# A change to a kernel

A Trainium2 kernel in raw Bass for eight cores. Each change is traced through the code before it is run; then its result is given, and at the end why.

## The inputs

From the reference program:

~~~python
kernel_name = 'mk_sandwich_d1_jaxref_1024_826f98'
def setup_inputs(seed: int = 0):
    np.random.seed(seed)
    _w = jnp.asarray
    def _L0_attn_setup():
        import math
        import jax, jax.numpy as jnp
        import numpy as np
        N_HEAD = 16
        STEP_DIM = 4
        def _make_mask(T):
            m = jnp.tril(jnp.ones((T, T), dtype=jnp.float32))
            cols = jnp.arange(T)
            keep_col = cols % STEP_DIM != STEP_DIM - 1
            return m * keep_col[None, :].astype(jnp.float32)
        key = jax.random.key(seed)
        ks = jax.random.split(key, 9)
        B, T, C = (2, 2048, 1024)
        s = 1.0 / math.sqrt(C)
        return {'x': jax.random.normal(ks[0], (B, T, C), dtype=jnp.float32), 'Wq': jax.random.normal(ks[1], (C, C), dtype=jnp.float32) * s, 'bq': jnp.zeros((C,), dtype=jnp.float32), 'Wk': jax.random.normal(ks[2], (C, C), dtype=jnp.float32) * s, 'bk': jnp.zeros((C,), dtype=jnp.float32), 'Wv': jax.random.normal(ks[3], (C, C), dtype=jnp.float32) * s, 'bv': jnp.zeros((C,), dtype=jnp.float32), 'Wp': jax.random.normal(ks[4], (C, C), dtype=jnp.float32) * s, 'bp': jnp.zeros((C,), dtype=jnp.float32)}
    _L0_attn_in = _L0_attn_setup()
    def _L0_ffn_setup():
        import jax, jax.numpy as jnp
        import numpy as np
        NUM_OPS, B, T, D = (8, 8, 512, 1024)
        key = jax.random.key(seed)
        k1, k2, k3, k4 = jax.random.split(key, 4)
        x = jax.random.normal(k1, (B, T, D), dtype=jnp.float32)
        W = jax.random.normal(k2, (NUM_OPS, D, D), dtype=jnp.float32) * 0.02
        b = jnp.zeros((NUM_OPS, D), dtype=jnp.float32)
        logits = 0.001 * jax.random.normal(k3, (NUM_OPS,), dtype=jnp.float32)
        u = jax.random.uniform(k4, (NUM_OPS,), dtype=jnp.float32, minval=1e-06, maxval=1.0 - 1e-06)
        return {'x': x, 'W': W, 'b': b, 'logits': logits, 'u': u}
    _L0_ffn_in = _L0_ffn_setup()
    _d = {
        "L0_attn_x": _L0_attn_in["x"],
        "L0_attn_Wq": _L0_attn_in["Wq"],
        "L0_attn_bq": _L0_attn_in["bq"],
        "L0_attn_Wk": _L0_attn_in["Wk"],
        "L0_attn_bk": _L0_attn_in["bk"],
        "L0_attn_Wv": _L0_attn_in["Wv"],
        "L0_attn_bv": _L0_attn_in["bv"],
        "L0_attn_Wp": _L0_attn_in["Wp"],
        "L0_attn_bp": _L0_attn_in["bp"],
        "L0_ffn_W": _L0_ffn_in["W"],
        "L0_ffn_b": _L0_ffn_in["b"],
        "L0_ffn_logits": _L0_ffn_in["logits"],
        "L0_ffn_u": _L0_ffn_in["u"],
    }
    _x0 = _d["L0_attn_x"]
    _d["L0_attn_x"] = jax.random.normal(jax.random.fold_in(jax.random.key(seed), 1), (4, 4096, 1024), dtype=_x0.dtype)
    del _x0
    return _d
~~~

## The kernel

This version passes the check below. Parts that the changes do not touch are left out, as marked.

~~~python
import numpy as np
import ml_dtypes
import concourse.bass as bass
import concourse.mybir as mybir
from concourse.bass_utils import run_bass_kernel_spmd
from concourse.bass_core_rust import IndirectOffsetOnAxis
F32 = mybir.dt.float32
BF16 = mybir.dt.bfloat16
I32 = mybir.dt.int32
AF = mybir.ActivationFunctionType
ALU = mybir.AluOpType
AX = mybir.AxisListType
B, T, C, H, D = 4, 4096, 1024, 16, 64
KT = 3072
TQ = 2048
NT = 4
EPS = 1e-5
SBUF_LOW = 2176
SBUF_HIGH = 229368
LOG8 = float(np.log(8.0))
BAND = 86
N0 = [0, 84, 170, 256, 340, 426]
DIAG = [[0], [1], [2, 5], [3, 4]]
def host_masks(r):
    m = np.zeros((128, 6, BAND), dtype=np.float32)
    for j in range(6):
        key = 128 * j + np.arange(128)
        pos = 4 * (key // 3) + key % 3
        query = 2 * (N0[j] + np.arange(BAND)) + r
        m[:, j, :] = pos[:, None] <= query[None, :]
    return np.ascontiguousarray(m.reshape(128, 6 * BAND))
def steps_of(t):
    full = [[(c, 0, 512, 0)] for c in range(6 * t)]
    diag = []
    for js in DIAG:
        off, parts = 0, []
        for j in js:
            parts.append((6 * t + j, N0[j], 512 - N0[j], off))
            off += 512 - N0[j]
        diag.append(parts)
    return full + diag
STEPS = []
FIRST, LAST = [], []
for _t in range(NT):
    for _hp in range(8):
        FIRST.append(len(STEPS) // 2)
        STEPS += [(8 * _t + _hp, parts) for parts in steps_of(_t)]
        LAST.append(len(STEPS) // 2 - 1)
NP = len(STEPS) // 2
BASE = [FIRST[8 * t] for t in range(NT)]
COUNT = [LAST[8 * t + 7] + 1 - FIRST[8 * t] for t in range(NT)]
def masked(s):
    k, parts = STEPS[s]
    return parts[0][0] >= 6 * (k // 8)
def unit_us(u):
    return {"K": 1.32, "Q": 1.73, "V": 1.73, "N": 0.4, "C": 0.2, "O": 1.73, "F": 1.73}[u[0]]
def proj_units(n):
    q = [("Q", n, e) for e in range(8)]
    k0, k1 = [[("K", g, e) for e in range(8)] for g in (2 * n, 2 * n + 1)]
    v0, v1 = [[("V", g, sc, eh) for sc in range(3) for eh in range(2)] for g in (2 * n, 2 * n + 1)]
    k0 = k0[:3] + [("N", "Q", n, 0)] + k0[3:6] + [("N", "Q", n, 1)] + k0[6:]
    v0 = v0[:3] + [("N", "K", 2 * n, 0)] + v0[3:5] + [("N", "K", 2 * n, 1)] + v0[5:]
    v1 = v1[:2] + [("N", "K", 2 * n + 1, 0)] + v1[2:4] + [("N", "K", 2 * n + 1, 1)] + v1[4:] + [("C", n)]
    return q + k0 + v0 + k1 + v1
def lead_units():
    t = [("T", i) for i in range(10)]
    k0, k1 = [[("K", g, e) for e in range(8)] for g in (0, 1)]
    q = [("Q", 0, e) for e in range(8)]
    v0, v1 = [[("V", g, sc, eh) for sc in range(3) for eh in range(2)] for g in (0, 1)]
    nk, nq = [("N", "K", g, h) for g in range(2) for h in range(2)], [("N", "Q", 0, h) for h in range(2)]
    out = t[:3] + k0[:6] + t[3:4] + k0[6:] + t[4:6] + k1[:5] + nk[:1] + k1[5:] + nk[1:2]
    out += v0[:1] + t[6:7] + v0[1:2] + nk[2:3] + v0[2:3] + t[7:8] + v0[3:4] + nk[3:] + v0[4:5] + t[8:9] + v0[5:] + t[9:]
    out += q + v1[:1] + nq[:1] + v1[1:3] + nq[1:] + v1[3:5] + [("C", 0)] + v1[5:]
    return out
def post_units():
    o = [[("O", s, eh) for eh in range(2)] for s in range(16)]
    f = [[("F", s, eh) for eh in range(2)] for s in range(16)]
    mid = o[0] + o[1]
    for s in range(2, 12):
        mid += o[s] + f[s - 2]
    mid += f[10] + f[11]
    end = o[12] + o[13] + o[14] + f[12] + o[15] + f[13] + f[14] + f[15]
    return mid, end
def spread(units, first, count):
    total = sum(unit_us(u) for u in units)
    out, done = {}, 0.0
    for u in units:
        n = 8 if u[0] in "KQVOF" else 1
        for c in range(n):
            here = out.setdefault(first + int(count * done / total), [])
            if here and here[-1][0] == u:
                here[-1] = (u, here[-1][1], c + 1)
            else:
                here.append((u, c, c + 1))
            done += unit_us(u) / n
    return out
def whole(u):
    return (u, 0, 8 if u[0] in "KQVOF" else 1)
def step_us(s):
    return sum(w for _, _, w, _ in STEPS[s][1]) / 512
def clock(fills):
    begin, end, now = [], {}, 0.0
    for m in range(NP):
        begin.append(now)
        wide = step_us(2 * m) + step_us(2 * m + 1)
        pe = 0.2 + 0.22 * wide
        for u, c0, c1 in fills.get(m, []):
            pe += unit_us(u) * (c1 - c0) / whole(u)[2]
            end[u] = now + pe
        pe += 0.1 + 0.44 * wide
        now += max(pe, 0.2 + 1.07 * wide)
    begin.append(now)
    return begin, end
def token_tiles():
    def kv(g):
        return [("kv", 384 * g + 128 * i, g % 2, 128 * i) for i in range(3)]
    def qt(n):
        return [("q", 512 * n + 128 * i, 2, 128 * i) for i in range(4)]
    out = kv(0) + kv(1) + qt(0)
    for n in range(1, 4):
        out += qt(n) + kv(2 * n) + kv(2 * n + 1)
    return out
TILES = token_tiles()
Q_TILE = [6, 10, 20, 30]
KV_TILE = [0, 3, 14, 17, 24, 27, 34, 37]
def make_order():
    ln = {i: [6.0, 8.7, 11.4, 24.0, 26.7, 29.4, 40.0, 42.7, 45.4, 48.1][i] for i in range(10)}
    come = {("K", 0, 0): 17.0, ("K", 0, 4): 25.0, ("V", 0, 0, 0): 44.0, ("Q", 0, 0): 57.0}
    lead, end, now = lead_units(), {}, 0.0
    for u in lead:
        if u[0] == "T":
            now = max(now, ln[u[1]] + 4.3)
        now = max(now, come.get(u, 0.0))
        now += 0.8 if u[0] == "T" else unit_us(u)
        end[u] = now
    lead_us = now + 1.0
    ln = {i: x - lead_us for i, x in ln.items()}
    end = {u: x - lead_us for u, x in end.items()}
    fills = {}
    for t in range(3):
        fills.update(spread(proj_units(t + 1), BASE[t], COUNT[t] * 0.94))
    mid, last = post_units()
    fills.update(spread(mid, BASE[3] + 1, COUNT[3] * 0.98))
    begin, fill_end = clock(fills)
    end.update(fill_end)
    end.update({u: begin[NP] + 17.0 + 2 * i for i, u in enumerate(last)})
    start = [begin[BASE[t]] for t in range(NT)] + [begin[NP]]
    ln.update({10 + i: end["Q", 0, 7] - 2.0 + 4.0 * i for i in range(4)})
    ln.update({14 + i: end["V", 1, 1, 1] + 5.0 + 4.0 * i for i in range(6)})
    for t in (0, 1):
        q_free, kv_free = end["Q", t + 1, 7], end["V", 2 * t + 2, 2, 1]
        ln.update({Q_TILE[t + 2] + i: max(q_free - 4.0, ln[Q_TILE[t + 2] - 1] + 4.0) + 4.2 * i for i in range(4)})
        ln.update({KV_TILE[2 * t + 4] + i: max(kv_free - 4.0, ln[KV_TILE[2 * t + 4] - 1] + 4.0) + 4.2 * i for i in range(3)})
        ln.update({KV_TILE[2 * t + 5] + i: start[t + 1] - 2.0 + 5.0 * i for i in range(3)})
    pe, dve, act, pool, sp = [], [], [], [], []
    for i, u in enumerate(lead):
        if u[0] == "T":
            pe.append((-200.0 + i, "turnin", u[1]))
        else:
            pe.append((-200.0 + i, "unit", whole(u)))
    for m in range(NP):
        pe.append((m, "qk", m))
        for i, u in enumerate(fills.get(m, [])):
            pe.append((m + 0.1 + 0.01 * i, "unit", u))
        pe.append((m + 1.5, "pv", m))
    for i, u in enumerate(last):
        pe.append((NP + 2.0 + i, "unit", whole(u)))
    squared = z_free = f_free = -200.0
    for u, x in end.items():
        if u[0] == "T":
            act.append((x + 0.1, "feature", u[1]))
        elif u[0] in "KQ":
            by_act = (u[1] // 2 if u[0] == "K" else u[1]) < 3
            (act if by_act else dve).append((x + 0.1, "evict", u))
        elif u[0] == "V":
            dve.append((x + 0.1, "evict", u))
        elif u[0] == "N":
            e4 = end[u[1], u[2], 4 * u[3] + 3]
            dve.append((max(e4 + 1.0, squared + 0.4), "square", u))
            squared = x
            dve.append((x + 0.1, "norm", u))
            if u[1:] in (("K", 3, 1), ("K", 5, 1), ("K", 7, 1), ("Q", 0, 1)):
                dve.append((x + 0.6, "bound", u[2] // 2))
        elif u[0] == "C":
            dve.append((x + 0.1, "cmax", u[1]))
            act.append((x + 0.6, "croot", u[1]))
            dve.append((x + 1.4, "negc", u[1]))
        elif u[0] == "O":
            late = 1.0 if x < start[4] else 0.4
            x = max(x, z_free)
            dve.append((x + 0.2, "zadd", u[1:]))
            if u[2] == 1:
                z_free = x + 1.2 + 5.6 * late
                dve.append((x + 1.2, "zstat", u[1]))
                act.append((x + 1.2 + 4.0 * late, "zroot", u[1]))
                dve.append((x + 1.2 + 5.5 * late, "x1", u[1]))
                act.append((x + 1.2 + 10.0 * late, "x1root", u[1]))
                dve.append((x + 1.2 + 11.5 * late, "ln3", u[1]))
                sp.append((x + 1.2 + 12.5 * late, "turn", u[1]))
        elif u[0] == "F":
            late = 1.0 if x < start[4] else 0.4
            x = max(x, f_free)
            dve.append((x + 0.2, "fadd", u[1:]))
            if u[2] == 1:
                f_free = x + 1.2 + 6.1 * late
                dve.append((x + 1.2, "fstat", u[1]))
                act.append((x + 1.2 + 4.0 * late, "froot", u[1]))
                dve.append((x + 1.2 + 6.0 * late, "final", u[1]))
                sp.append((x + 1.2 + 9.0 * late, "store", u[1]))
                if u[1] + 4 < 16:
                    sp.append((x + 1.2 + 12.0 * late, "resid", u[1] + 4))
    for s in range(4):
        sp.append((start[3] - 1.0 + 0.01 * s, "resid", s))
    for i in range(40):
        x = ln[i]
        dve.append((x, "stats", i))
        if i < 10:
            act.append((x + 2.0, "rstd", i))
            dve.append((x + 3.3, "apply", i))
        else:
            act.append((x + 2.4, "rstd", i))
            dve.append((x + 4.3, "apply", i))
            sp.append((x + 5.3, "feature", i))
            if i + 3 < 40:
                sp.append((x + 5.4, "token", i + 3))
    sp.append((-400.0, "consts", 0))
    for i in range(10):
        sp.append((-399.0 + i, "token", i))
    sp.append((-396.5, "consts", 1))
    for i in range(3):
        sp.append((-250.0 + i, "token", 10 + i))
    dve.append((-400.0, "fixed", 0))
    act.append((-400.0, "warm", 0))
    act.append((ln[9] + 3.0, "gumbel", 0))
    dve.append((ln[9] + 12.0, "select", 0))
    dve.append((ln[39] + 4.4, "ones", 0))
    for m in range(NP):
        for a in range(2):
# ... lines 239 to 256 left out
PE_Q, DVE_Q, ACT_Q, POOL_Q, SP_Q = make_order()
def numbers(queue, *kinds):
    out = {}
    for _, kind, key in queue:
        if kind in kinds:
            out[key] = len(out) + 1
    return out
UNITS = [part[0] for _, kind, part in PE_Q if kind == "unit" and part[1] == 0]
UNIT_N = {u: i + 1 for i, u in enumerate(UNITS)}
EVD_N = numbers(DVE_Q, "evict")
EVA_N = numbers(ACT_Q, "evict")
SQ_N = numbers(DVE_Q, "square")
SQUARES = list(SQ_N)
NORM_N = numbers(DVE_Q, "norm")
MASK_N = numbers(POOL_Q, "mask")
ZADD_N = numbers(DVE_Q, "zadd")
FADD_N = numbers(DVE_Q, "fadd")
def build_nc():
    nc = bass.Bass("TRN2", target_bir_lowering=False, dynamic_dma_scratch_size=2048)
    xq_d = nc.dram_tensor("xq", [TQ, C], F32, kind="ExternalInput").ap()
    xkv_d = nc.dram_tensor("xkv", [KT, C], F32, kind="ExternalInput").ap()
    wq_d = nc.dram_tensor("wq", [C, C], F32, kind="ExternalInput").ap()
    wk_d = nc.dram_tensor("wk", [C, C], F32, kind="ExternalInput").ap()
    wv_d = nc.dram_tensor("wv", [C, C], F32, kind="ExternalInput").ap()
    wp_d = nc.dram_tensor("wp", [C, C], F32, kind="ExternalInput").ap()
    bq_d = nc.dram_tensor("bq", [128, 8], F32, kind="ExternalInput").ap()
    bk_d = nc.dram_tensor("bk", [128, 8], F32, kind="ExternalInput").ap()
    bv_d = nc.dram_tensor("bv", [1, C], F32, kind="ExternalInput").ap()
    bp_d = nc.dram_tensor("bp", [1, C], F32, kind="ExternalInput").ap()
    wf_d = nc.dram_tensor("wf", [8 * C, C], F32, kind="ExternalInput").ap()
    bf_d = nc.dram_tensor("bf", [8, C], F32, kind="ExternalInput").ap()
    lu_d = nc.dram_tensor("lu", [1, 16], F32, kind="ExternalInput").ap()
    mk_d = nc.dram_tensor("mk", [128, 6 * BAND], F32, kind="ExternalInput").ap()
    out_d = nc.dram_tensor("out", [TQ, C], F32, kind="ExternalOutput").ap()
    zscr_d = nc.dram_tensor("zscr", [32, C], F32, kind="Internal").ap()
# ... lines 292 to 306 left out
    def sb(name, shape, dt):
        size = int(np.prod(shape[1:])) * (2 if dt == BF16 else 4)
        place[name] = top[0]
        top[0] += (size + 31) // 32 * 32
        assert top[0] <= SBUF_HIGH
        return nc.alloc_sbuf_tensor_at(name, shape, dt, offset=place[name])
    def over(name, shape, dt, home, skip=0):
        return nc.alloc_sbuf_tensor_at(name, shape, dt, offset=place[home] + skip)
    Ksb = sb("Ksb", [128, 8, 8, 384], BF16)
    Vsb = sb("Vsb", [128, 24, 1040], BF16)
    QY = sb("QY", [128, NT, 8, 512], BF16)
    wkb = sb("wkb", [128, 8, C], BF16)
    wqb = sb("wqb", [128, 8, C], BF16)
    wvb = sb("wvb", [128, 8, C], BF16)
# ... lines 321 to 356 left out
    wpb = over("wpb", [128, 8, C], BF16, "wqb")
    wfb = over("wfb", [128, 8, C], BF16, "wkb")
    bpb = over("bpb", [128, C], F32, "wvb")
    bfb = over("bfb", [128, C], F32, "wvb", 4096)
# ... lines 361 to 366 left out
    sps = [nc.alloc_psum_tensor(f"sps{i}", [128, 2, 512], F32) for i in range(2)]
    yab = nc.alloc_psum_tensor("yab", [128, 1024], F32)
    pj = [nc.alloc_psum_tensor(f"pj{i}", [128, 512], F32) for i in range(2)]
    def sem(name):
        return nc.alloc_semaphore(name=name)
    s_lead = [sem(f"s_lead{i}") for i in range(10)]
    s_tok = [sem(f"s_tok{i}") for i in range(3)]
    s_turnin = sem("s_turnin")
    s_feat = sem("s_feat")
    s_cbf = sem("s_cbf")
    s_const = sem("s_const")
    s_lu = sem("s_lu")
    s_bv = sem("s_bv")
    s_w = {(n, h): sem(f"s_{n}{h}") for n in ("wk", "wq", "wv", "wp") for h in range(2)}
    s_mk = sem("s_mk")
    s_wf = [sem(f"s_wf{c}") for c in range(8)]
    s_bf = sem("s_bf")
    s_bp = sem("s_bp")
    s_fm = [sem(f"s_fm{i}") for i in range(2)]
    s_fixed = sem("s_fixed")
    s_gum = sem("s_gum")
    s_warm = sem("s_warm")
    s_sel = sem("s_sel")
    s_bn = sem("s_bn")
    s_stat = sem("s_stat")
    s_logv = sem("s_logv")
    s_rstd = sem("s_rstd")
    s_apply = sem("s_apply")
    s_unit = sem("s_unit")
    s_evd = sem("s_evd")
    s_eva = sem("s_eva")
    s_sq = sem("s_sq")
    s_norm = sem("s_norm")
    s_bnd = sem("s_bnd")
    s_cmax = sem("s_cmax")
    s_clog = sem("s_clog")
    s_croot = sem("s_croot")
    s_negc = sem("s_negc")
    s_qk = sem("s_qk")
    s_exp = sem("s_exp")
    s_mask = sem("s_mask")
    s_pv = sem("s_pv")
    s_ycopy = sem("s_ycopy")
    s_zrow = [sem(f"s_zrow{i}") for i in range(2)]
    s_zinv = sem("s_zinv")
    s_zout = sem("s_zout")
    s_zback = sem("s_zback")
    s_ynorm = sem("s_ynorm")
    s_res = [sem(f"s_res{i}") for i in range(4)]
    s_zadd = sem("s_zadd")
    s_zbn = sem("s_zbn")
    s_zstat = sem("s_zstat")
    s_zlog = sem("s_zlog")
    s_zroot = sem("s_zroot")
    s_x1 = sem("s_x1")
    s_xbn = sem("s_xbn")
    s_xstat = sem("s_xstat")
    s_xlog = sem("s_xlog")
    s_xroot = sem("s_xroot")
    s_ln3 = sem("s_ln3")
    s_turn = [sem(f"s_turn{i}") for i in range(2)]
    s_fadd = sem("s_fadd")
    s_fbn = sem("s_fbn")
    s_fstat = sem("s_fstat")
    s_flog = sem("s_flog")
    s_froot = sem("s_froot")
    s_fin = sem("s_fin")
    s_done = sem("s_done")
    s_out = [sem(f"s_out{i}") for i in range(4)]
    def evicted(u):
        if u[0] in "KQV":
            return (s_eva, EVA_N[u]) if u in EVA_N else (s_evd, EVD_N[u])
        if u[0] == "N":
            return s_norm, NORM_N[u]
        if u[0] == "C":
            return s_cmax, u[1] + 1
        return (s_zadd, ZADD_N[u[1:]]) if u[0] == "O" else (s_fadd, FADD_N[u[1:]])
    def fm_view(i):
        _, _, slot, col = TILES[i]
        return fm[slot][:, :, col:col + 128]
    def x_of(i):
        return xs_lead[i] if i < 10 else xs_in[i % 3]
    def turn_bank(i):
        return sps[i % 2][:, (i // 2) % 2, :].bitcast(BF16).rearrange("p (c f) -> p c f", c=8)
    def tensor_engine():
        PE = nc.tensor
        def wait_tiles(first, count):
            if first < 10:
                PE.wait_ge(s_feat, first + count)
            else:
                for i in (first + count - 2, first + count - 1):
                    PE.wait_ge(s_fm[i % 2], 16 * (i // 2 - 4))
        def turnin(i):
            PE.wait_ge(s_apply, i + 1)
            if i >= 4:
                PE.wait_ge(s_feat, i - 3)
            for c in range(8):
                mm = PE.transpose(turn_bank(i)[:, c, :], tok[i % 2][:, 128 * c:128 * c + 128], cbf[:, 160:288])
            mm.then_inc(s_turnin, 1)
        def unit(part):
            u, c0, c1 = part
            n = UNIT_N[u]
            ps = pj[n % 2]
            if n > 2 and c0 == 0:
                free_sem, free_n = evicted(UNITS[n - 3])
                PE.wait_ge(free_sem, free_n)
            if u[0] == "K":
                _, g, e = u
                if e == 0 and c0 == 0:
                    wait_tiles(KV_TILE[g], 3)
                if g == 0 and e % 4 == 0:
                    PE.wait_ge(s_w["wk", e // 4], 16)
                for c in range(c0, c1):
                    mm = PE.matmul(ps[:, 0:384], wkb[:, c, 128 * e:128 * e + 128], fm[g % 2][:, c, :],
                                   start=(c == 0), stop=(c == 7))
            elif u[0] == "Q":
                _, t, e = u
                if e == 0 and c0 == 0:
                    wait_tiles(Q_TILE[t], 4)
                for c in range(c0, c1):
                    if t == 0 and e == 0 and c % 4 == 0:
                        PE.wait_ge(s_w["wq", c // 4], 16)
                    mm = PE.matmul(ps[:], wqb[:, c, 128 * e:128 * e + 128], fmQ[:, c, :],
                                   start=(c == 0), stop=(c == 7))
            elif u[0] == "V":
                _, g, sc, eh = u
                for c in range(c0, c1):
                    if (g, sc, eh) == (0, 0, 0) and c % 4 == 0:
                        PE.wait_ge(s_w["wv", c // 4], 16)
                    mm = PE.matmul(ps[:], fm[g % 2][:, c, 128 * sc:128 * sc + 128],
                                   wvb[:, c, 512 * eh:512 * eh + 512], start=(c == 0), stop=(c == 7))
            elif u[0] == "N":
                w = 384 if u[1] == "K" else 512
                PE.wait_ge(s_sq, SQ_N[u])
                for j in range(4):
                    mm = PE.matmul(ps[32 * j:32 * j + 32, 0:w], cbf[:, 0:32], ksq[:, w * j:w * j + w],
                                   start=True, stop=True, tile_position=(0, 32 * j))
            elif u[0] == "C":
                PE.wait_ge(s_bnd, 4 * (u[1] + 1))
                mm = PE.matmul(ps[:, 0:8], cbf[:, 32:160], prodm[:], start=True, stop=True)
            elif u[0] == "O":
                _, s, eh = u
                t, j = s // 4, s % 4
                if j == 0 and eh == 0 and c0 == 0:
                    PE.wait_ge(s_ynorm, 16 * (t + 1))
                for c in range(c0, c1):
                    if s == 0 and eh == 0 and c % 4 == 0:
                        PE.wait_ge(s_w["wp", c // 4], 16)
                    mm = PE.matmul(ps[:], QY[:, t, c, 128 * j:128 * j + 128],
                                   wpb[:, c, 512 * eh:512 * eh + 512], start=(c == 0), stop=(c == 7))
            else:
                _, s, eh = u
                if eh == 0 and c0 == 0:
                    PE.wait_ge(s_turn[s % 2], 16 * (s // 2 + 1))
                for c in range(c0, c1):
                    if s == 0 and eh == 0:
                        PE.wait_ge(s_wf[c], 16)
                    mm = PE.matmul(ps[:], ln3T[s % 2][:, c, :],
                                   wfb[:, c, 512 * eh:512 * eh + 512], start=(c == 0), stop=(c == 7))
            if c1 == whole(u)[2]:
                mm.then_inc(s_unit, 1)
        def qk(m):
            for s in (2 * m, 2 * m + 1):
                k, parts = STEPS[s]
                t, hp = k // 8, k % 8
                if s == 2 * FIRST[8 * t]:
                    qk_ready(t)
                if s >= 2:
                    PE.wait_ge(s_exp, s - 1)
                for c, n0, w, off in parts:
                    g, kc = c // 3, 128 * (c % 3)
                    PE.matmul(sps[s % 2][:, 0, off:off + w], Ksb[0:64, g, hp, kc:kc + 128],
                              QY[0:64, t, hp, n0:n0 + w], start=True, stop=True, tile_position=(0, 0))
                    mm = PE.matmul(sps[s % 2][:, 1, off:off + w], Ksb[64:128, g, hp, kc:kc + 128],
                                   QY[64:128, t, hp, n0:n0 + w], start=True, stop=True, tile_position=(64, 0))
                mm.then_inc(s_qk, 1)
        def qk_ready(t):
            for u in (("K", 2 * t, 7), ("K", 2 * t + 1, 7), ("Q", t, 7)):
                ev_sem, ev_n = evicted(u)
                PE.wait_ge(ev_sem, ev_n)
        def pv(m):
            k, _ = STEPS[2 * m]
            t, hp = k // 8, k % 8
            if m == FIRST[k]:
                if hp == 0:
                    PE.wait_ge(s_evd, EVD_N["V", 2 * t + 1, 2, 1])
                if t == 3 and hp == 0:
                    PE.wait_ge(s_fixed, 4)
                if k > 0:
                    PE.wait_ge(s_ycopy, k)
            for s in (2 * m, 2 * m + 1):
                if masked(s):
                    PE.wait_ge(s_mask, MASK_N[s])
                else:
                    PE.wait_ge(s_exp, s + 1)
                _, parts = STEPS[s]
                for c, n0, w, off in parts:
                    first = s == 2 * FIRST[k]
                    final = s == 2 * LAST[k] + 1 and off + w == 428
                    for hd in range(2):
                        h = 2 * hp + hd
                        mm = PE.matmul(yab[0:65, 512 * hd + n0:512 * hd + n0 + w],
                                       Vsb[:, c, 65 * h:65 * h + 65], Pr[:, s % 4, hd, off:off + w],
                                       start=first, stop=final)
            mm.then_inc(s_pv, 1)
        PE.wait_ge(s_cbf, 16)
        for _, kind, key in PE_Q:
            if kind == "unit":
                unit(key)
            elif kind == "turnin":
                turnin(key)
            elif kind == "qk":
                qk(key)
            else:
                pv(key)
    def vector_engine():
        V = nc.vector
        def stats(i):
            x, st = x_of(i), lnst[:, i % 2, :]
            if i < 10:
                V.wait_ge(s_lead[i], 16)
            else:
                V.wait_ge(s_tok[i % 3], 16 * ((i - 10) // 3 + 1))
            V.bn_stats(out=st[:, 0:6], in_=x[:, 0:512]).then_inc(s_bn, 1)
            V.bn_stats(out=st[:, 6:12], in_=x[:, 512:1024]).then_inc(s_bn, 1)
            V.wait_ge(s_bn, 2 * i + 2)
            V.bn_aggr(out=st[:, 12:14], in_=st[:, 0:12]).then_inc(s_stat, 1)
        def apply(i):
            st = lnst[:, i % 2, :]
            V.wait_ge(s_rstd, i + 1)
            if i >= 12:
                V.wait_ge(s_fm[i % 2], 16 * (i // 2 - 5))
            elif i >= 2:
                V.wait_ge(s_turnin, i - 1)
            V.tensor_scalar(out=tok[i % 2][:], in0=x_of(i)[:], scalar1=st[:, 12:13], scalar2=st[:, 15:16],
                            op0=ALU.subtract, op1=ALU.mult).then_inc(s_apply, 1)
        def evict(u):
            ps = pj[UNIT_N[u] % 2]
            V.wait_ge(s_unit, UNIT_N[u])
            if u[0] == "V":
                _, g, sc, eh = u
                if u == ("V", 0, 0, 0):
                    V.wait_ge(s_bv, 16)
                dst = Vsb[:, 3 * g + sc, :].rearrange("p (h c) -> p h c", c=65)[:, 8 * eh:8 * eh + 8, 0:64]
                V.tensor_tensor(out=dst, in0=ps[:].rearrange("p (h c) -> p h c", c=64),
                                in1=bvb[:, 512 * eh:512 * eh + 512].rearrange("p (h c) -> p h c", c=64),
                                op=ALU.add).then_inc(s_evd, 1)
# ... lines 614 to 621 left out
        def square(u):
            _, what, n, half = u
            ev_sem, ev_n = evicted((what, n, 4 * half + 3))
            V.wait_ge(ev_sem, ev_n)
            if SQ_N[u] > 1:
                V.wait_ge(s_unit, UNIT_N[SQUARES[SQ_N[u] - 2]])
            if what == "K":
                src = Ksb[:, n, 4 * half:4 * half + 4, :].rearrange("p e f -> p (e f)")
                V.tensor_tensor(out=ksq[:, 0:1536], in0=src, in1=src, op=ALU.mult).then_inc(s_sq, 1)
            else:
                src = QY[:, n, 4 * half:4 * half + 4, :].rearrange("p e f -> p (e f)")
                V.tensor_tensor(out=ksq[:], in0=src, in1=src, op=ALU.mult).then_inc(s_sq, 1)
        def norm(u):
            _, what, n, half = u
            ps = pj[UNIT_N[u] % 2]
            V.wait_ge(s_unit, UNIT_N[u])
            if what == "K":
                V.reduce_max(out=nkm[:, half, n:n + 1], in_=ps[:, 0:384], axis=AX.X).then_inc(s_norm, 1)
            else:
                V.reduce_max(out=nqm[:, half:half + 1], in_=ps[:], axis=AX.X).then_inc(s_norm, 1)
        def bound(n):
            V.wait_ge(s_norm, max(NORM_N["N", "K", 2 * n + 1, 1], NORM_N["N", "Q", n, 1]))
            V.reduce_max(out=dgt[:, 0:2], in_=nkm[:, :, 0:2 * n + 2], axis=AX.X).then_inc(s_bnd, 1)
            V.wait_ge(s_bnd, 4 * n + 1)
            V.tensor_tensor(out=dgt[:, 2:4], in0=dgt[:, 0:2], in1=nqm[:], op=ALU.mult).then_inc(s_bnd, 1)
            V.wait_ge(s_bnd, 4 * n + 2)
            for h in range(2):
                V.tensor_scalar(out=prodm[:, 4 * h:4 * h + 4], in0=cfs[:, 16 + 4 * h:20 + 4 * h],
                                scalar1=dgt[:, 2 + h:3 + h], scalar2=None, op0=ALU.mult).then_inc(s_bnd, 1)
        def cmax(n):
            V.wait_ge(s_unit, UNIT_N["C", n])
            V.tensor_scalar(out=cc[:], in0=pj[UNIT_N["C", n] % 2][:, 0:8], scalar1=1e-12, scalar2=None,
                            op0=ALU.max).then_inc(s_cmax, 1)
        def negate(n):
            V.wait_ge(s_croot, n + 1)
            V.tensor_scalar(out=negc[:, 8 * n:8 * n + 8], in0=cc[:], scalar1=0.5, scalar2=-1.0,
                            op0=ALU.add, op1=ALU.mult).then_inc(s_negc, 1)
# ... lines 659 to 678 left out
        def ycopy(k):
            V.wait_ge(s_pv, LAST[k] + 1)
            if k >= 2:
                V.wait_ge(s_ynorm, 2 * k - 2)
            V.tensor_copy(out=yev[k % 2][:], in_=yab[0:65, :]).then_inc(s_ycopy, 1)
        def zinv(k):
            V.wait_ge(s_zrow[k % 2], 16 * (k // 2 + 1))
            V.reciprocal(out=zi[:, k % 2, :], in_=zr[:, k % 2, :]).then_inc(s_zinv, 1)
        def ynorm(k):
            t, hp = k // 8, k % 8
            V.wait_ge(s_zback, 16 * (k + 1))
            V.tensor_tensor(out=QY[0:64, t, hp, :], in0=yev[k % 2][0:64, 0:512], in1=zb[:, 0:512],
                            op=ALU.mult).then_inc(s_ynorm, 1)
            V.tensor_tensor(out=QY[64:128, t, hp, :], in0=yev[k % 2][0:64, 512:1024], in1=zb[:, 512:1024],
                            op=ALU.mult).then_inc(s_ynorm, 1)
        def zadd(key):
            s, eh = key
            u = ("O", s, eh)
            if u == ("O", 0, 0):
                V.wait_ge(s_bp, 16)
            V.wait_ge(s_unit, UNIT_N[u])
            if s > 0:
                V.wait_ge(s_x1, 2 * s - 1)
                V.wait_ge(s_zbn, 2 * s - 1 + eh)
            V.tensor_tensor(out=zf[:, 512 * eh:512 * eh + 512], in0=pj[UNIT_N[u] % 2][:],
                            in1=bpb[:, 512 * eh:512 * eh + 512], op=ALU.add).then_inc(s_zadd, 1)
        def zstat(s):
            st = zst[:, s % 2, :]
            for eh in range(2):
                V.wait_ge(s_zadd, ZADD_N[s, eh])
                V.bn_stats(out=st[:, 6 * eh:6 * eh + 6], in_=zf[:, 512 * eh:512 * eh + 512]).then_inc(s_zbn, 1)
            V.wait_ge(s_zbn, 2 * s + 2)
            V.bn_aggr(out=st[:, 12:14], in_=st[:, 0:12]).then_inc(s_zstat, 1)
        def x1(s):
            st, xt = zst[:, s % 2, :], xst[:, s % 2, :]
            V.wait_ge(s_zroot, s + 1)
            V.wait_ge(s_res[s % 4], 16 * (s // 4 + 1))
            V.scalar_tensor_tensor(out=xr[s % 4][:], in0=zf[:], scalar=st[:, 15:16], in1=xr[s % 4][:],
                                   op0=ALU.mult, op1=ALU.add).then_inc(s_x1, 1)
            V.tensor_tensor(out=sml[:, s % 4, 0:1], in0=st[:, 12:13], in1=st[:, 15:16], op=ALU.mult).then_inc(s_x1, 1)
            V.wait_ge(s_x1, 2 * s + 1)
            for eh in range(2):
                V.bn_stats(out=xt[:, 6 * eh:6 * eh + 6], in_=xr[s % 4][:, 512 * eh:512 * eh + 512]).then_inc(s_xbn, 1)
            V.wait_ge(s_xbn, 2 * s + 2)
            V.bn_aggr(out=xt[:, 12:14], in_=xt[:, 0:12]).then_inc(s_xstat, 1)
        def layer3(s):
            xt = xst[:, s % 2, :]
            V.wait_ge(s_xroot, s + 1)
            if s > 0:
                V.wait_ge(s_turn[(s - 1) % 2], 16 * ((s - 1) // 2 + 1))
            V.tensor_scalar(out=ln3[:], in0=xr[s % 4][:], scalar1=xt[:, 12:13], scalar2=xt[:, 15:16],
                            op0=ALU.subtract, op1=ALU.mult).then_inc(s_ln3, 1)
        def fadd(key):
            s, eh = key
            u = ("F", s, eh)
            if u == ("F", 0, 0):
                V.wait_ge(s_bf, 16)
            V.wait_ge(s_unit, UNIT_N[u])
            if s > 0:
                V.wait_ge(s_fin, 2 * s - 1)
            V.tensor_tensor(out=ff[:, 512 * eh:512 * eh + 512], in0=pj[UNIT_N[u] % 2][:],
                            in1=bfb[:, 512 * eh:512 * eh + 512], op=ALU.add).then_inc(s_fadd, 1)
        def fstat(s):
            st = fst[:, s % 2, :]
            for eh in range(2):
                V.wait_ge(s_fadd, FADD_N[s, eh])
                V.bn_stats(out=st[:, 6 * eh:6 * eh + 6], in_=ff[:, 512 * eh:512 * eh + 512]).then_inc(s_fbn, 1)
            V.wait_ge(s_fbn, 2 * s + 2)
            V.bn_aggr(out=st[:, 12:14], in_=st[:, 0:12]).then_inc(s_fstat, 1)
        def final(s):
            st, x = fst[:, s % 2, :], xr[s % 4]
            V.wait_ge(s_froot, s + 1)
            V.scalar_tensor_tensor(out=x[:], in0=ff[:], scalar=st[:, 15:16], in1=x[:],
                                   op0=ALU.mult, op1=ALU.add).then_inc(s_fin, 1)
            V.scalar_tensor_tensor(out=sml[:, s % 4, 1:2], in0=st[:, 12:13], scalar=st[:, 15:16],
                                   in1=sml[:, s % 4, 0:1], op0=ALU.mult, op1=ALU.add).then_inc(s_fin, 1)
            V.wait_ge(s_fin, 2 * s + 2)
            V.tensor_scalar(out=x[:], in0=x[:], scalar1=sml[:, s % 4, 1:2], scalar2=None,
                            op0=ALU.subtract).then_inc(s_done, 1)
# ... lines 758 to 790 left out
            elif kind == "ynorm":
                ynorm(key)
            elif kind == "zadd":
                zadd(key)
            elif kind == "zstat":
                zstat(key)
            elif kind == "x1":
                x1(key)
            elif kind == "ln3":
                layer3(key)
            elif kind == "fadd":
                fadd(key)
            elif kind == "fstat":
                fstat(key)
            else:
                final(key)
    def scalar_engine():
        A = nc.scalar
        def rstd(i):
            st = lnst[:, i % 2, :]
            A.wait_ge(s_stat, i + 1)
            A.activation(out=st[:, 14:15], in_=st[:, 13:14], func=AF.Ln, bias=cst[:, 0:1],
                         scale=1.0).then_inc(s_logv, 1)
            A.wait_ge(s_logv, i + 1)
            A.activation(out=st[:, 15:16], in_=st[:, 14:15], func=AF.Exp, scale=-0.5).then_inc(s_rstd, 1)
        def feature(i):
            A.wait_ge(s_turnin, i + 1)
            A.activation(out=fm_view(i), in_=turn_bank(i), func=AF.Copy).then_inc(s_feat, 1)
        def zroot(s):
            st = zst[:, s % 2, :]
            A.wait_ge(s_zstat, s + 1)
            A.activation(out=st[:, 14:15], in_=st[:, 13:14], func=AF.Ln, bias=cst[:, 0:1],
                         scale=1.0).then_inc(s_zlog, 1)
            A.wait_ge(s_zlog, s + 1)
            A.activation(out=st[:, 15:16], in_=st[:, 14:15], func=AF.Exp, scale=-0.5).then_inc(s_zroot, 1)
        def x1root(s):
            st = xst[:, s % 2, :]
            A.wait_ge(s_xstat, s + 1)
            A.activation(out=st[:, 14:15], in_=st[:, 13:14], func=AF.Ln, bias=cst[:, 0:1],
                         scale=1.0).then_inc(s_xlog, 1)
            A.wait_ge(s_xlog, s + 1)
            A.activation(out=st[:, 15:16], in_=st[:, 14:15], func=AF.Exp, scale=-0.5).then_inc(s_xroot, 1)
        def froot(s):
            st = fst[:, s % 2, :]
            A.wait_ge(s_fstat, s + 1)
            A.activation(out=st[:, 14:15], in_=st[:, 13:14], func=AF.Ln, bias=cst[:, 0:1],
                         scale=1.0).then_inc(s_flog, 1)
            A.wait_ge(s_flog, s + 1)
            A.activation(out=st[:, 15:16], in_=st[:, 14:15], func=AF.Exp, scale=-0.5).then_inc(s_froot, 1)
        def evict(u):
            ps = pj[UNIT_N[u] % 2]
            if u == ("K", 0, 0):
                A.wait_ge(s_const, 48)
            A.wait_ge(s_unit, UNIT_N[u])
            if u[0] == "K":
                _, g, e = u
                A.activation(out=Ksb[:, g, e, :], in_=ps[:, 0:384], func=AF.Identity,
                             bias=bkc[:, e:e + 1], scale=1.0).then_inc(s_eva, 1)
            else:
                _, t, e = u
                A.activation(out=QY[:, t, e, :], in_=ps[:], func=AF.Identity,
                             bias=bqc[:, e:e + 1], scale=1.0).then_inc(s_eva, 1)
        def croot(n):
            A.wait_ge(s_cmax, n + 1)
            A.activation(out=cc[:], in_=cc[:], func=AF.Ln).then_inc(s_clog, 1)
            A.wait_ge(s_clog, n + 1)
            A.activation(out=cc[:], in_=cc[:], func=AF.Exp, scale=0.5, bias=cst[:, 1:2]).then_inc(s_croot, 1)
        def exp(s):
            k, parts = STEPS[s]
            wide = sum(w for _, _, w, _ in parts)
            if s == 2 * FIRST[k] and k % 8 == 0:
                A.wait_ge(s_negc, k // 8 + 1)
            A.wait_ge(s_qk, s + 1)
            if s >= 4:
                A.wait_ge(s_pv, s // 2 - 1)
            A.activation(out=Pr[:, s % 4, :, 0:wide], in_=sps[s % 2][:, :, 0:wide], func=AF.Exp,
                         bias=negc[:, k:k + 1], scale=0.125).then_inc(s_exp, 1)
        for _, kind, key in ACT_Q:
            if kind == "warm":
                A.wait_ge(s_fixed, 2)
                A.activation(out=gt[:, 0:1], in_=cst[:, 0:1], func=AF.Ln).then_inc(s_warm, 1)
            elif kind == "feature":
                feature(key)
            elif kind == "gumbel":
                A.wait_ge(s_lu, 16)
                A.wait_ge(s_warm, 1)
                A.activation(out=gt[:, 0:8], in_=lub[:, 8:16], func=AF.Ln).then_inc(s_gum, 1)
                A.wait_ge(s_gum, 1)
                A.activation(out=gt[:, 8:16], in_=gt[:, 0:8], func=AF.Ln, scale=-1.0).then_inc(s_gum, 1)
            elif kind == "rstd":
                rstd(key)
            elif kind == "evict":
                evict(key)
            elif kind == "croot":
                croot(key)
            elif kind == "exp":
                exp(key)
            elif kind == "zroot":
                zroot(key)
            elif kind == "x1root":
                x1root(key)
            else:
                froot(key)
    def pool_engine():
        G = nc.gpsimd
        def load(name, dst, src, h):
            G.dma_start(out=dst[:, :, 512 * h:512 * h + 512],
                        in_=src[:, 512 * h:512 * h + 512].rearrange("(c p) f -> p c f", p=128)
                        ).then_inc(s_w[name, h], 16)
        def mask(s):
            k, parts = STEPS[s]
            G.wait_ge(s_exp, s + 1)
            for i, (c, _, _, off) in enumerate(parts):
                j = c - 6 * (k // 8)
                view = Pr[:, s % 4, :, off:off + BAND]
                op = G.tensor_tensor(out=view, in0=view, in1=mk[:, j:j + 1, :].broadcast_to([128, 2, BAND]),
                                     op=ALU.mult)
            op.then_inc(s_mask, 1)
        def load_rows(name, dst, src, h):
            G.dma_start(out=dst[:, 4 * h:4 * h + 4, :],
                        in_=src[512 * h:512 * h + 512, :].rearrange("(c p) f -> p c f", p=128)
                        ).then_inc(s_w[name, h], 16)
        for _, kind, key in POOL_Q:
            if kind == "weights":
                load("wk", wkb, wk_d, 0)
                load("wk", wkb, wk_d, 1)
                G.wait_ge(s_w["wk", 1], 16)
                load_rows("wv", wvb, wv_d, 0)
                load_rows("wv", wvb, wv_d, 1)
                G.wait_ge(s_w["wv", 1], 16)
                load_rows("wq", wqb, wq_d, 0)
                load_rows("wq", wqb, wq_d, 1)
                G.dma_start(out=mk[:].rearrange("p j f -> p (j f)"), in_=mk_d).then_inc(s_mk, 16)
                G.wait_ge(s_mk, 16)
            elif kind == "mask":
                mask(key)
            elif kind == "wp":
                G.wait_ge(s_unit, UNIT_N["Q", 3, 7])
                load_rows("wp", wpb, wp_d, 0)
                load_rows("wp", wpb, wp_d, 1)
            elif kind == "wf":
                G.wait_ge(s_sel, 8)
                G.wait_ge(s_unit, UNIT_N["K", 7, 7])
                for c in range(8):
                    G.indirect_dma_start(out=wfb[:, c, :], out_offset=None, in_=wf_d,
                                         in_offset=IndirectOffsetOnAxis(gcol[:, c:c + 1], 0)
                                         ).then_inc(s_wf[c], 16)
            else:
                G.wait_ge(s_unit, UNIT_N["V", 7, 2, 1])
                G.indirect_dma_start(out=bfb[:], out_offset=None, in_=bf_d,
                                     in_offset=IndirectOffsetOnAxis(gidx[:, 0:1], 0)).then_inc(s_bf, 16)
    def sync_engine():
        S = nc.sync
        def token(i):
            what, row, _, _ = TILES[i]
            src = xkv_d if what == "kv" else xq_d
            if i < 10:
                if i == 3:
                    S.wait_ge(s_w["wk", 0], 16)
                if i == 6:
                    S.wait_ge(s_w["wv", 0], 16)
                S.dma_start(out=x_of(i)[:], in_=src[row:row + 128, :]).then_inc(s_lead[i], 16)
            else:
                if i == 10:
                    S.wait_ge(s_w["wq", 0], 16)
                S.wait_ge(s_apply, i - 2 if i >= 13 else i % 3 + 1)
                S.dma_start(out=x_of(i)[:], in_=src[row:row + 128, :]).then_inc(s_tok[i % 3], 16)
        def feature(i):
            what, row, slot, _ = TILES[i]
            S.wait_ge(s_apply, i + 1)
            if what == "q" and row >= 512:
                S.wait_ge(s_unit, UNIT_N["Q", row // 512 - 1, 7])
            if what == "kv" and row >= 768:
                S.wait_ge(s_unit, UNIT_N["V", row // 384 - 2, 2, 1])
            S.dma_start(out=fm_view(i), in_=tok[i % 2][:], transpose=True).then_inc(s_fm[i % 2], 16)
        for _, kind, key in SP_Q:
            if kind == "token":
                token(key)
            elif kind == "consts" and key == 0:
                S.dma_start(out=cbf[:], in_=cbf_c).then_inc(s_cbf, 16)
            elif kind == "consts":
                S.dma_start(out=lub[:], in_=lu_d[0].partition_broadcast(128)).then_inc(s_lu, 16)
                S.dma_start(out=cfs[:], in_=cf_c).then_inc(s_const, 16)
                S.dma_start(out=bqc[:], in_=bq_d).then_inc(s_const, 16)
                S.dma_start(out=bkc[:], in_=bk_d).then_inc(s_const, 16)
                S.dma_start(out=bvb[:], in_=bv_d[0].partition_broadcast(128)).then_inc(s_bv, 16)
            elif kind == "feature":
                feature(key)
            elif kind == "zrow":
                S.wait_ge(s_ycopy, key + 1)
                S.dma_start(out=zr[:, key % 2, :], in_=yev[key % 2][64:65, :]).then_inc(s_zrow[key % 2], 16)
            elif kind == "zout":
                S.wait_ge(s_zinv, key + 1)
                S.dma_start(out=zscr_d[key].rearrange("(p f) -> p f", p=128),
                            in_=zi[:, key % 2, :]).then_inc(s_zout, 16)
            elif kind == "zback":
                S.wait_ge(s_zout, 16 * (key + 1))
                if key > 0:
                    S.wait_ge(s_ynorm, 2 * key)
                S.dma_start(out=zb[:], in_=zscr_d[key].partition_broadcast(64)).then_inc(s_zback, 16)
            elif kind == "biases":
                S.wait_ge(s_unit, UNIT_N["V", 7, 2, 1])
                S.dma_start(out=bpb[:], in_=bp_d[0].partition_broadcast(128)).then_inc(s_bp, 16)
            elif kind == "resid":
                if key == 0:
                    S.wait_ge(s_unit, UNIT_N["V", 7, 2, 1])
                if key >= 4:
                    S.wait_ge(s_out[key % 4], 16 * (key // 4))
                S.dma_start(out=xr[key % 4][:], in_=xq_d[128 * key:128 * key + 128, :]).then_inc(s_res[key % 4], 16)
            elif kind == "turn":
                S.wait_ge(s_ln3, key + 1)
                if key >= 2:
                    S.wait_ge(s_unit, UNIT_N["F", key - 2, 1])
                S.dma_start(out=ln3T[key % 2][:], in_=ln3[:], transpose=True).then_inc(s_turn[key % 2], 16)
            else:
                S.wait_ge(s_done, key + 1)
                S.dma_start(out=out_d[128 * key:128 * key + 128, :], in_=xr[key % 4][:]).then_inc(s_out[key % 4], 16)
        for i in range(4):
            S.wait_ge(s_out[i], 64)
    tensor_engine()
    vector_engine()
    scalar_engine()
    pool_engine()
    sync_engine()
    return nc
_NC_CACHE = {}
def _get_nc():
    if "nc" not in _NC_CACHE:
        _NC_CACHE["nc"] = build_nc()
    return _NC_CACHE["nc"]
def kernel(L0_attn_x, L0_attn_Wq, L0_attn_bq, L0_attn_Wk, L0_attn_bk,
# ... lines 1022 to 1024 left out
    wq = np.ascontiguousarray(np.asarray(L0_attn_Wq, dtype=np.float32))
    wk = np.ascontiguousarray(np.asarray(L0_attn_Wk, dtype=np.float32))
    wv = np.ascontiguousarray(np.asarray(L0_attn_Wv, dtype=np.float32))
    wp = np.ascontiguousarray(np.asarray(L0_attn_Wp, dtype=np.float32))
# ... lines 1029 to 1043 left out
    for core in range(8):
        b, r = core // 2, core % 2
        xb = x[b]
        in_maps.append({
            "xq": np.ascontiguousarray(xb[r::2]),
            "xkv": np.ascontiguousarray(xb.reshape(T // 4, 4, C)[:, 0:3, :].reshape(KT, C)),
            "wq": wq, "wk": wk, "wv": wv, "wp": wp,
            "bq": bq_c, "bk": bk_c, "bv": bv_r, "bp": bp_r,
            "wf": wf, "bf": bf, "lu": lu, "mk": masks[r],
# ... lines 1053 to 1061 left out
~~~

## The check

Each version is built for the chip and then run in the instruction-level simulator with its race detector on. The run must end, and the outputs must be finite and agree with the reference within bounds. A version can fail by a data race, a semaphore race, a deadlock, NaN or inf, wrong values, a read of memory that it has not written, or a refusal by the build. The simulator fills memory that was never written with NaN and refuses most reads of bytes that still belong to an earlier tile.

## Change 1, to the kernel above

~~~diff
--- before.py
+++ after.py
@@ -69,7 +69,7 @@
     v0, v1 = [[("V", g, sc, eh) for sc in range(3) for eh in range(2)] for g in (0, 1)]
     nk, nq = [("N", "K", g, h) for g in range(2) for h in range(2)], [("N", "Q", 0, h) for h in range(2)]
     out = t[:3] + k0[:6] + t[3:4] + k0[6:] + t[4:6] + k1[:5] + nk[:1] + k1[5:] + nk[1:2]
-    out += v0[:1] + t[6:7] + v0[1:2] + nk[2:3] + v0[2:3] + t[7:8] + v0[3:4] + nk[3:] + v0[4:5] + t[8:9] + v0[5:] + t[9:]
+    out += t[6:7] + v0[:2] + t[7:8] + nk[2:3] + v0[2:4] + t[8:9] + nk[3:] + v0[4:5] + t[9:] + v0[5:]
     out += q + v1[:1] + nq[:1] + v1[1:3] + nq[1:] + v1[3:5] + [("C", 0)] + v1[5:]
     return out
 def post_units():
@@ -124,8 +124,8 @@
 Q_TILE = [6, 10, 20, 30]
 KV_TILE = [0, 3, 14, 17, 24, 27, 34, 37]
 def make_order():
-    ln = {i: [6.0, 8.7, 11.4, 24.0, 26.7, 29.4, 40.0, 42.7, 45.4, 48.1][i] for i in range(10)}
-    come = {("K", 0, 0): 17.0, ("K", 0, 4): 25.0, ("V", 0, 0, 0): 44.0, ("Q", 0, 0): 57.0}
+    ln = {i: [6.0, 8.7, 11.4, 18.5, 21.2, 23.9, 35.0, 37.7, 42.0, 45.0][i] for i in range(10)}
+    come = {("K", 0, 0): 18.0, ("V", 0, 0, 0): 36.0, ("Q", 0, 0): 53.0}
     lead, end, now = lead_units(), {}, 0.0
     for u in lead:
         if u[0] == "T":
@@ -474,9 +474,9 @@
                 _, g, e = u
                 if e == 0 and c0 == 0:
                     wait_tiles(KV_TILE[g], 3)
-                if g == 0 and e % 4 == 0:
-                    PE.wait_ge(s_w["wk", e // 4], 16)
                 for c in range(c0, c1):
+                    if (g, e) == (0, 0) and c % 4 == 0:
+                        PE.wait_ge(s_w["wk", c // 4], 16)
                     mm = PE.matmul(ps[:, 0:384], wkb[:, c, 128 * e:128 * e + 128], fm[g % 2][:, c, :],
                                    start=(c == 0), stop=(c == 7))
             elif u[0] == "Q":
@@ -893,10 +893,6 @@
                 froot(key)
     def pool_engine():
         G = nc.gpsimd
-        def load(name, dst, src, h):
-            G.dma_start(out=dst[:, :, 512 * h:512 * h + 512],
-                        in_=src[:, 512 * h:512 * h + 512].rearrange("(c p) f -> p c f", p=128)
-                        ).then_inc(s_w[name, h], 16)
         def mask(s):
             k, parts = STEPS[s]
             G.wait_ge(s_exp, s + 1)
@@ -912,8 +908,8 @@
                         ).then_inc(s_w[name, h], 16)
         for _, kind, key in POOL_Q:
             if kind == "weights":
-                load("wk", wkb, wk_d, 0)
-                load("wk", wkb, wk_d, 1)
+                load_rows("wk", wkb, wk_d, 0)
+                load_rows("wk", wkb, wk_d, 1)
                 G.wait_ge(s_w["wk", 1], 16)
                 load_rows("wv", wvb, wv_d, 0)
                 load_rows("wv", wvb, wv_d, 1)
~~~

### Trace

1. The hunks, in order.
 - `lead_units`: reorders turn-ins 6 to 9, the six V units of group 0, and `nk[2]`, `nk[3]`. It touches `pj` banks, `sps` turn banks, `tok`, `ksq`, and the orders of the PE, DVE and ACT queues.
 - `make_order`: new `ln` and `come` estimates, which move queue positions only.
 - PE K unit: the `wk` wait goes from `e % 4 == 0` to `c % 4 == 0` in unit (0,0).
 - Pool: `load` is removed and `wk` goes through `load_rows`. Touched: `wkb`, `s_w["wk", h]`.

2. Is any unit lost or doubled? The new line holds t6, v0[0:2], t7, nk2, v0[2:4], t8, nk3, v0[4], t9, v0[5]. That is six V units, four turn-ins and two N units, as before. T still runs 0 to 9 in order, so `s_turnin` and `s_feat` counts still name the right tile.

3. PE clock by hand, in µs before the shift by `lead_us`. T0 11.1, T1 13.8, T2 16.5. K0 e0 starts at `come` 18.0: e0 19.32, e3 23.28, e5 25.92. T3 26.72, K0 e7 29.36, T4 30.16, T5 30.96. K1 e0 32.28, e3 36.24, e4 37.56, nk0 37.96, e5 39.28, e7 41.92, nk1 42.32. T6 43.12, v00 44.85, v01 46.58, T7 47.38, nk2 47.78, v02 49.51, v03 51.24, T8 52.04, nk3 52.44, v04 54.17, T9 54.97, v05 56.70, Q e0 58.43, Q e7 70.54.

4. DVE order that follows (stats at `ln`, apply at +3.3): apply2 14.7, stats3 18.5, stats4 21.2, apply3 21.8, stats5 23.9, square nk0 24.28, apply4 24.5, apply5 27.2, stats6 35.0, stats7 37.7, norm nk0 38.06, apply6 38.3, square nk1 38.36, apply7 41.0, stats8 42.0, norm nk1 42.42, square nk2 42.72, evict v00 44.95, stats9 45.0, apply8 45.3, evict v01 46.68, norm nk2 47.88, square nk3 48.18, apply9 48.3, evict v02 49.61, evict v03 51.34, norm nk3 52.54.

5. ACT order: rstd3 20.5, rstd4 23.2, evict K03 23.38, rstd5 25.9, evict K05 26.02, feature3 26.82, feature4 30.26, feature5 31.06, evict K13 36.34, rstd6 37.0, evict K14 37.66, evict K15 39.38, rstd7 39.7, evict K16 40.7, evict K17 42.02, feature6 43.22, rstd8 44.0, rstd9 47.0, feature7 47.48, gumbel 48.0, feature8 52.14, feature9 55.07.

6. Can `apply(i)`, which waits `V.wait_ge(s_turnin, i - 1)`, block the DVE ahead of something that turnin(i-2) needs?
 - apply5 waits T3. PE before T3 has K0 e0 to e5, evicted on ACT, and T3 needs apply3, which is earlier.
 - apply6 waits T4, which needs apply4 and `s_feat` 1.
 - apply7 waits T5 (apply5), and rstd7, which sits behind evict K15. Unit K15 follows nk0, and its bank comes free with evict K14 on ACT. Nothing later on DVE is needed.
 - apply8 waits T6, ahead of v00 on PE, which needs apply6.
 - apply9 waits T7, which comes after v01. The bank of v01 was nk1's, freed by norm nk1 at 42.42; T7 needs apply7 and `s_feat` 4 (feature3). rstd9 needs stats9 only.
 No cycle.

7. Can square nk0, now between stats5 and apply4, stall everything? It waits `evicted(("K", 0, 3))`. That evict follows rstd4 on ACT, which needs stats4 (21.2, earlier). Unit K03 is ahead of T3 on PE and needs features 0 to 2, hence apply0 to apply2. All precede the square.

8. N units against their squares. nk1 waits square nk1 (38.36), which waits unit nk0, already taken by norm nk0. nk2 waits square nk2 (42.72), which waits unit nk1 and evict K13. nk3 waits square nk3 (48.18), which waits unit nk2 and evict K17. So `ksq` is rewritten only after its previous reader has finished.

9. Is a `pj` bank overwritten early? Unit n waits on `UNITS[n - 3]`, which is unit n-2. The neighbours: v00, after K17 and nk1, waits evict K17. v01 waits nk1. nk2, after v00 and v01, waits evict v00 (44.95). v02 waits evict v01. v03 waits norm nk2 (47.88). nk3, after v02 and v03, waits evict v02 (49.61). v04 waits evict v03. v05 waits norm nk3. Each of these stands on DVE or ACT ahead of anything that depends on the waiting unit. `EVD_N`, `EVA_N` and `NORM_N` are recomputed from the queues, so the counts fit.

10. Turn banks are four deep: T6 waits `s_feat` 3, T7 4, T8 5, T9 6. With features 0 to 5 done before K1, T6 to T9 are held for banks only by features already past. qk(0) takes `sps` without an exp wait, but `qk_ready` waits evict Q07 on ACT, behind feature9 in the same strict FIFO queue.

11. `lnst` is two slots deep. stats(i) must follow apply(i-2) on DVE: stats5 23.9 after apply3 21.8, stats8 42.0 after apply6 38.3, stats9 45.0 after apply7 41.0. Each apply waited its own rstd, so ACT has finished with the slot.

12. From Q on, times are sums from the Q start, so they keep their distances to `lead_us`; ln10 = 70.54 - 2.0, and V(1,1,1) ends at 78.26, so ln14 = 83.26 is above ln13 = 80.54. Only gumbel (48.0) and select (57.0) move relative to the rest. Gumbel waits `s_lu` and `s_warm`, a DMA and the first ACT work. The body of select is left out, but gumbel is far ahead of it.

13. Is `wkb` read before it lands? `load_rows` h writes `dst[:, 4 * h:4 * h + 4, :]` from rows 512h to 512h+511, split `(c p)`, so chunk c holds rows 128c to 128c+127, the same mapping as before. Unit (0,0) runs c 0 to 7 whole: c = 0 waits `s_w["wk", 0]`, c = 4 waits `s_w["wk", 1]`. Every later K unit follows on the in-order PE queue, with both halves landed. Each semaphore gets one DMA of 16, and the Trainium skill's DMA page says the full 16 means all data landed.

14. Is the new DMA legal? It casts fp32 to bf16, which the Trainium skill's DMA page ties to GpSimd, and it is issued there. Its shape equals the `wv` loads. A name check: `load` had only the two `wk` calls; `wp` uses `load_rows`. Removed waits: only `e % 4` at e = 4, now covered at (0,0) c = 4. SP tokens 3, 6 and 10 still wait `wk`0, `wv`0, `wq`0, and Pool reaches these without any compute.

15. Homes of `xs_lead` and `fm` are left out. Relative to the V evicts, the applies moved earlier (apply9 now ahead of evict v02), so reads of lead tiles end sooner. The sort in `make_order` is left out as well; ordering by the first tuple entry is taken from the way entries are built.

16. Weighing: no fault found. The riskiest spot is apply9, blocking DVE until T7, with v01 and nk1 ahead of T7; it closes with `V.wait_ge(s_unit, UNIT_N[u])` in norm nk1 and with evict v01, both earlier in the DVE queue. The riskiest new read is `wkb` at c = 4, closed by `PE.wait_ge(s_w["wk", c // 4], 16)`. The forecast is a pass.

Verdict before the run: it passes the check (chance of passing: 92 in 100).

### Result

The version passed the check. It also gave the right result on a Trainium2 chip.

## Why change 1 passed

A near version deadlocked:

~~~text
DeadlockException: Deadlock detected!
simulate(): machine quiescent with 5 timeline(s) still parked — deadlock:
  Core 0: PE waits for DVE, DVE waits for PE.
  Core 0: PE is stuck at I-358 (EventSemaphore, just before kernel.py:496): s_evd (Sem150) is 1 and must be >= 2. DVE I-5182 (TensorTensor, kernel.py:611) would add 1, but comes 3 instructions after I-5179, where DVE is stuck; 70 more instructions would add to it.
  Core 0: DVE is stuck at I-5179 (EventSemaphore, just before kernel.py:601): s_turnin (Sem113) is 7 and must be >= 8. PE I-376 (Matmult, kernel.py:464) would add 1, but comes 18 instructions after I-358, where PE is stuck; 2 more instructions would add to it.
[cut]
~~~

From that version to this one:

~~~diff
--- before.py
+++ after.py
@@ -70,5 +70,5 @@
     nk, nq = [("N", "K", g, h) for g in range(2) for h in range(2)], [("N", "Q", 0, h) for h in range(2)]
     out = t[:3] + k0[:6] + t[3:4] + k0[6:] + t[4:6] + k1[:5] + nk[:1] + k1[5:] + nk[1:2]
-    out += v0[:1] + t[6:7] + v0[1:2] + nk[2:3] + v0[2:3] + t[7:8] + v0[3:4] + nk[3:] + v0[4:5] + t[8:9] + v0[5:] + t[9:]
+    out += t[6:7] + v0[:2] + t[7:8] + nk[2:3] + v0[2:4] + t[8:9] + nk[3:] + v0[4:5] + t[9:] + v0[5:]
     out += q + v1[:1] + nq[:1] + v1[1:3] + nq[1:] + v1[3:5] + [("C", 0)] + v1[5:]
     return out
@@ -125,5 +125,5 @@
 KV_TILE = [0, 3, 14, 17, 24, 27, 34, 37]
 def make_order():
-    ln = {i: [6.0, 8.7, 11.4, 18.5, 21.2, 23.9, 34.0, 36.7, 39.4, 42.1][i] for i in range(10)}
+    ln = {i: [6.0, 8.7, 11.4, 18.5, 21.2, 23.9, 35.0, 37.7, 42.0, 45.0][i] for i in range(10)}
     come = {("K", 0, 0): 18.0, ("V", 0, 0, 0): 36.0, ("Q", 0, 0): 53.0}
     lead, end, now = lead_units(), {}, 0.0
~~~

The place most easily broken is `apply(9)`. It runs `V.wait_ge(s_turnin, i - 1)` with value 8, so the DVE stands still until T7 is done; everything PE runs before T7 must therefore need nothing that stands behind `apply(9)` on the DVE.

The near version broke this. By its clock apply9 stood at 42.1 + 3.3 = 45.4 and evict v01 at 46.68. Its PE order was v01, nk2, v02, T7, and v02 reuses the `pj` bank of v01, so `PE.wait_ge(free_sem, free_n)` asked `s_evd` for 2. The message shows this: PE holds at `s_evd` 1 of 2, DVE at `s_turnin` 7 of 8. I-376, the end of T7, comes 18 instructions after I-358: eight matmuls, two waits, eight transposes.

Here `v0[:2] + t[7:8]` puts T7 directly after v01. The bank wait of v01 is norm nk1 (42.42), ahead of apply9. The new `ln` also puts apply9 at 48.3, behind evict v01 (46.68). By hand each edit alone breaks this cycle; neither alone was run. The rule, a bank or turn-in wait against two in-order queues, comes from the code and the message.

The trace in hindsight. The forecast was right. Step 6 decided it: it names T7 after v01 and norm nk1 as what frees v01's bank.

Step 15 is false: "the applies moved earlier (apply9 now ahead of evict v02)". In the earlier kernel apply9 was at 51.4 between evicts v01 (50.22) and v02 (52.35), and stands between the same two now.

Step 6, "rstd9 needs stats9 only", is false for the queue: rstd9 (47.0) also stands behind feature6 (43.22) on ACT, which waits T6; still no cycle.

Step 16 closes partly with evict v01, but T7 does not need it; v02, now later, does.

The times in steps 3 to 5 recount. Step 15 rested on the left-out sort and homes, step 12 partly on select. The pass settles those for the simulator.

To carry over. When turn-ins and units are reordered on PE or queue times are re-estimated, check for each `apply(i)` that waits on `s_turnin` that all PE work up to turn-in i-2 needs from the DVE, directly or through ACT, only work (stats, evictions, norms, squares, applies) placed before that apply.
